# A change to a kernel

A Trainium2 kernel in raw Bass. Each change is traced through the code before it is run; then its result is given, and at the end why.

## The inputs

From the reference program:

~~~python
kernel_name = 'mk_vit_tower_d1_tok_img768_r4_7cfedf'
~~~

The reference program's inputs, by name, type and shape:

~~~text
x: float32 [64, 12, 224, 224]
L0_tok_channel_weights: float32 [12, 192]
L0_attn_w_qkv: float32 [192, 576]
L0_attn_w_proj: float32 [192, 192]
L0_attn_b_proj: float32 [192]
L0_ffn_router_w: float32 [8, 192]
L0_ffn_w1: float32 [8, 192, 768]
L0_ffn_b1: float32 [8, 768]
L0_ffn_w2: float32 [8, 768, 192]
L0_ffn_b2: float32 [8, 192]
~~~

## The kernel

This version passes the check below. Parts that the changes do not touch are left out, as marked.

~~~python
from contextlib import ExitStack
import numpy as np
import concourse.bass as bass
from concourse import mybir
ALU = mybir.AluOpType
ACT = mybir.ActivationFunctionType
F32 = mybir.dt.float32
F32R = mybir.dt.float32r
BF16 = mybir.dt.bfloat16
I32 = mybir.dt.int32
U32 = mybir.dt.uint32
AX = mybir.AxisListType
B, C, IMG, PATCH = 64, 12, 224, 16
G = IMG // PATCH
NTOK = G * G
E = 192
HEADS, HD = 12, 16
NE, FF = 8, 768
EPS = 1e-5
IPS = 4
STEPS = B // IPS
# ... lines 22 to 26 left out
U = C + 1
NF = U * (U + 1) // 2
# ... lines 29 to 34 left out
RES = E + NE
ROW = E + NE + 1
T = 512
# ... lines 38 to 45 stand in the diff
IDLE = NE * CAP
CHUNKS = 14
XSLOTS = 7
HALVES = 2
SUMS = NSUM // (CHUNKS * HALVES)
TILES_PER_STEP = 3
PRO = 4
WIDE = 2
MIDDLE = (STEPS - PRO + WIDE) * TILES_PER_STEP
TU = TP // 2
TAIL = 7
TILES = MIDDLE + TAIL * TILES_PER_STEP
for _s in range(PRO, STEPS):
    assert 2 * NTOK * IPS * _s - T * (TILES_PER_STEP * (_s - PRO + 1) + 1) > NE * (T - 1)
assert 2 * NTOK * IPS * (PRO - 1) - T > NE * (T - 1)
assert 2 * TOKENS - T * (MIDDLE - 1) > NE * (T - 1)
assert 2 * TOKENS - T * MIDDLE + NE * (128 * TU - 1) < 128 * TU * (TILES - MIDDLE + 1)
# ... lines 63 to 71 left out
def constants():
    c = np.zeros((128, CONSTS), np.float32)
    def put(name, a, rows):
        o, w = _C[name]
        c[:rows, o:o + w] = np.asarray(a, np.float32).reshape(rows, w)
    put("ident", np.eye(128), 128)
    w = IPS * C
    put("mixinit", np.eye(w, 2 * w), w)
    put("spread", np.tile(np.eye(C), (1, IPS)), C)
    put("block", np.kron(np.eye(IPS), np.ones((C, C))), w)
    first = np.zeros((U, NF))
    second = np.zeros((U, NF))
    once = np.ones(NF)
    for i in range(U):
        for k in range(i, U):
            f = FOFF[i] + k - i
            first[i, f] = second[k, f] = 1
            if i == k:
                once[f] = 0.5
    put("self", np.concatenate([first * once, second], 1), U)
    put("selg", np.concatenate([first * once, second, second * once, first], 1), U)
    e00 = np.zeros((U, U))
    e00[0, 0] = 1
    put("e00", e00, U)
    wv = np.zeros((U, HEADS, HV))
    wv[0, :, HD] = 1
    put("wvinit", wv, U)
    put("iota", np.tile(np.arange(NE), (128, 1)), 128)
    put("base", np.tile(np.arange(NE) * CAP, (128, 1)), 128)
    t = np.arange(NT)
    put("ids", (t % IPS) * NTOK + (t // IPS) * TOK + np.arange(TOK)[:, None], TOK)
    put("tri", np.arange(TOK)[:, None] < np.where(np.arange(128) < TOK, np.arange(128), 0), TOK)
    pad = np.arange(TOKENS, TOKENS + T, dtype=np.int32).reshape(128, TP)
    return c, pad
# ... lines 106 to 128 stand in the diff
        def sb(name, shape, dt=F32):
            return ctx.enter_context(nc.sbuf_tensor(name, shape, dt))
        def sem(name):
            return ctx.enter_context(nc.semaphore(name))
        ps = ctx.enter_context(nc.psum_tensor("ps", [128, 8, 512], F32))
# ... lines 134 to 143 left out
        pad = sb("pad", [128, TP, ROW])
# ... lines 145 to 180 left out
        rows = sb("rows", [TOK, NT, ROW])
# ... lines 182 to 186 left out
        pick = sb("pick", [128, 8])
        hotE = sb("hotE", [128, 3, NE])
        tmpE = sb("tmpE", [128, NE])
# ... lines 190 to 204 stand in the diff
        gate = sb("gate", [128, 3, TP])
        ys = sb("ys", [128, 3, TP, E])
        def part_of(t):
            flat = t.rearrange("p a b -> p (a b)") if len(t.shape) == 3 else t.rearrange("p a b c -> p (a b c)")
            used = [0]
            def view(rows, *dims):
                n = int(np.prod(dims))
# ... lines 212 to 216 left out
        in_hid, in_xr = part_of(hid[:]), part_of(xr[:])
        repeat = in_hid(IPS * C, IPS * C * 8)
        resT = in_hid(KH, 4, KA)
# ... lines 220 to 222 left out
        afac = in_xr(NF, 2, 2 * NF).rearrange("p a (b f) -> p a b f", b=2)
        cws, cwc, rts = in_xr(C, E), in_xr(C, E), in_xr(NE, E)
        b2f = in_xr(NE, 2, E)
# ... lines 226 to 232 stand in the diff
        d_cst, d_cw, d_w, d_b2, d_pad = sem("d_cst"), sem("d_cw"), sem("d_w"), sem("d_b2"), sem("d_pad")
        d_x = [sem(f"d_x{i}") for i in range(XSLOTS)]
# ... lines 235 to 241 stand in the diff
            "dve": ["copies", "cwc", "router", "cwT", "rtT", "gram", "wide", "mix", "mixg", "b2", "amat"]
                   + [f"score{h}" for h in range(HEADS)] + ["score"],
            "act": ["resT", "logits", "values", "qk", "bmat"] + [f"factors{h}" for h in range(HEADS)],
# ... lines 245 to 247 left out
        s_set = {e: sem(f"set_{e}") for e in SETUP}
        def given(engine, name, ins):
            ins.then_inc(s_set[engine], 1)
        def set_wait(eng, engine, name):
            eng.wait_ge(s_set[engine], SETUP[engine].index(name) + 1)
        s_dve = sem("dve_step")
        s_dvs = sem("dve_setup")
        s_dvp = sem("dve_pick")
        s_dvg = sem("dve_gate")
        s_pooled = sem("pooled")
        s_mix = sem("mix_ready")
        s_phi = sem("phi_ready")
        s_g, s_phT = sem("moments_ready"), sem("phiT_turned")
        s_gts, s_phTs = sem("moments_copied"), sem("phiT_copied")
        s_gw, s_gws = sem("gw_ready"), sem("gw_copied")
        s_u, s_us = sem("u_ready"), sem("u_copied")
        s_num, s_att = sem("num_ready"), sem("att_ready")
        s_turn, s_tA, s_tB = sem("att_turned"), sem("attT_by_act"), sem("attT_by_dve")
        s_res, s_h1 = sem("residual_ready"), sem("residual_copied")
        s_gap, s_th, s_norm = sem("gap_ready"), sem("tanh_ready"), sem("rows_normalised")
        s_mask, s_rank = sem("mask_ready"), sem("rank_ready")
        s_slots = sem("slots_ready")
        s_pick = sem("tile_picked")
# ... lines 271 to 277 stand in the diff
        s_avail = sem("lists_counted")
        s_waits = sem("waits_passed")
        s_ends = sem("list_ends_ready")
        NUMB, TURN, RESB = (1, 2, 0, 1), (2, 0, 1, 2), (0, 1, 2, 0)
        USES = ("M0", "M1", "M2", "X0", "M3", "X1", "M4", "M5")
        def bank(b, name):
            return 3 + (len(USES) * b + USES.index(name)) % 3
        in_tail = [False]
        at_end = [False]
        def groups(j):
            if isinstance(j, int):
                return TP if j < MIDDLE else TU
# ... lines 290 to 294 left out
        def adds_before(j):
            if groups(j) == TP:
                return j * (16 * TP) + 16 * TP
            return (j - MIDDLE) * (16 * TU) + 16 * TP * (MIDDLE + 1)
        def factors(h):
            return ps[0:NF, 3 + h % FB, 0:4 * NF].rearrange("p (a b f) -> p b a f", a=2, b=2)
        now = [0, -1]
        def loads_to(ahead, each):
            return (now[0] + (now[1] + ahead) // TILES_PER_STEP) * each + each
        wv3 = const("wvinit", U).rearrange("p (h v) -> p h v", h=HEADS)
        outv = out[0:TOKENS].rearrange("(b h p) e -> b p h e", h=2, p=TOK)
        def tiles_do(eng, handlers, s=None, i=None, with_tiles=True, with_step=True, pooling=True, last=False):
            part = 0
            lists = [LAST if last else STEP_ALONE]
            if with_tiles:
                lists = TAIL_ORDER if at_end[0] else ORDER
# ... lines 311 to 317 stand in the diff
                                                   *([int(name[before + 1:])] if name[before + 1:] else []))
                    elif name[0] == "P":
                        if with_step and pooling and "P" in handlers:
                            handlers["P"](s, part)
                        part += 1
                    elif with_step:
                        stage, quarter = (name.split(".") + [""])[0:2] if name[0] != "Q" else ("Q", name[1:])
                        if stage in handlers:
                            handlers[stage](s, *([int(quarter)] if quarter else []))
        def schedule(eng, handlers, before_tail=None):
            tiles_do(eng, handlers, s=0, with_tiles=False)
            with eng.Fori(1, PRO - 1) as s:
                tiles_do(eng, handlers, s=s, with_tiles=False)
            tiles_do(eng, handlers, s=PRO - 1, with_tiles=False, last=True)
            with eng.Fori(PRO, STEPS - 1) as s:
                tiles_do(eng, handlers, s=s, i=s - PRO)
            s = STEPS - 1
            tiles_do(eng, handlers, s=s, i=s - PRO, pooling=False)
            if before_tail:
                before_tail()
            at_end[0] = True
            for i in range(WIDE):
                tiles_do(eng, handlers, i=i + MIDDLE // TILES_PER_STEP - WIDE, with_step=False)
            in_tail[0] = True
            with eng.Fori(0, TAIL) as i:
                tiles_do(eng, handlers, i=i + MIDDLE // TILES_PER_STEP, with_step=False)
            in_tail[0] = at_end[0] = False
        def after_first(s):
            return not isinstance(s, int) or s > 0
        def later(stage):
            return lambda s, *a: stage(s, *a) if after_first(s) else None
        def wait_first(eng, signal, value):
            eng.wait_ge(signal, value)
            eng.sem_inc(s_waits, 1)
        block = ctx.enter_context(nc.Block())
        @block.sync
        def _(sp):
            sp.dma_start(cst[:], consts).then_inc(d_cst, 16)
            def load_chunk(s, k):
                sp.dma_start(xbuf[:, k % XSLOTS].rearrange("p h n w -> p (h n w)"),
                             x[bass.ds(s * (CHUNKS * 128) + k * 128, 128)]).then_inc(d_x[k % XSLOTS], 16)
            weights = [
                (wqkv, w_qkv.rearrange("(h p) f -> p h f", p=KH)),
                (resA[:, 0:E], w_proj[0:KA]), (resB[0:E - KA, 0:E], w_proj[KA:E]),
                (resB[E - KA:E - KA + C, 0:E], cw),
                (resB[E - KA + C:KB, 0:E], b_proj.rearrange("(a e) -> a e", a=1)),
                (b2f[:, 0, :], b2), (padi[:], padids),
            ]
            for dst, src in ((cws[:], cw), (rts[:], router)):
# ... lines 367 to 376 left out
            set_wait(sp, "pool", "pad")
            sp.dma_start(rows_d[IDLE:IDLE + T].rearrange("(p n) c -> p n c", n=TP), pad[:]).then_inc(d_pad, 16)
            sp.dma_start(out[TOKENS:TOKENS + T].rearrange("(p n) c -> p n c", n=TP),
                         pad[:, :, 0:E]).then_inc(d_pad, 16)
# ... lines 381 to 386 stand in the diff
                if p % HALVES == HALVES - 1 and (k < CHUNKS or steps_left[0]):
                    sp.wait_ge(s_pooled, s * PARTS + PARTS + p + 1)
                    load_chunk(s + 1 + k // CHUNKS, k % CHUNKS)
            def load_rows(j, buf, listed, first=False):
                wait_first(sp, s_pick, j + 1)
                row = sp.value_load(seli[0:1, buf, 1:2], min_val=0, max_val=IDLE)
                if not first:
                    wait_first(sp, s_xt, j * 2 - 2)
# ... lines 395 to 397 left out
                g = groups(j)
                sp.dma_start(xr[:, buf, 0:g], rows_d[bass.ds(row, 128 * g)]
                             .rearrange("(p n) c -> p n c", n=g)).then_inc(d_rows[buf], 16)
# ... lines 401 to 416 stand in the diff
                load_rows(j + 2, (b + 2) % 3, listed[0])
            def J(j, b):
                load_w1(j + 2, (b + 2) % 3)
            def S10(s):
                if isinstance(s, int) and s < PRO - 1:
                    for e in range(s * NE // (PRO - 1), (s + 1) * NE // (PRO - 1)):
                        sp.dma_start(w2a[:, e].rearrange("p m f -> p (m f)"), w2[e]).then_inc(d_w2, 16)
                sp.wait_ge(s_h1, s * IPS + IPS)
                for hf in range(2):
                    sp.dma_start(outv[bass.ds(s * IPS, IPS), :, hf].rearrange("b p e -> p b e"),
                                 h1s[:, hf * IPS:(hf + 1) * IPS, 0:E]).then_inc(d_h1, 16)
            def G4(s):
                for j in range(2):
                    load_rows(j, j, PRO - 1, first=True)
                    load_w1(j, j, first=True)
            handlers = {"P": P, "L": L, "J": J, "S10": S10, "G4": G4}
# ... lines 433 to 442 left out
            for e in range(NE):
                end = sp.value_load(endi[0:1, e:e + 1], min_val=e * CAP,
                                    max_val=e * CAP + TOKENS)
                sp.dma_start(rows_d[bass.ds(end, T)].rearrange("(p n) c -> p n c", n=TP), pad[:]).then_inc(d_pad, 16)
            sp.wait_ge(d_pad, 32 + 16 * NE)
            listed[0] = STEPS
            at_end[0] = True
            for i in range(WIDE):
                tiles_do(sp, handlers, i=i + MIDDLE // TILES_PER_STEP - WIDE, with_step=False)
            in_tail[0] = True
            with sp.Fori(0, TAIL) as i:
                tiles_do(sp, handlers, i=i + MIDDLE // TILES_PER_STEP, with_step=False)
            in_tail[0] = at_end[0] = False
            sp.wait_ge(d_add, adds_before(TILES))
# ... lines 457 to 464 stand in the diff
            given("pool", "zeros", nc.gpsimd.memset(pad[:], 0.0))
            nc.gpsimd.memset(phi[:, :, 0:1], 1.0)
            nc.gpsimd.memset(att[:, :, ATT - 1:ATT], 1.0)
            nc.gpsimd.memset(mask[:], 0.0)
# ... lines 469 to 474 stand in the diff
            given("pool", "pad", nc.gpsimd.tensor_copy(pad[:, :, ROW - 1:ROW].bitcast(I32), padi[:].unsqueeze(2)))
            def Q(s, q):
                if q == 0:
                    wait_first(pool, s_norm, s * 4 + 4)
                    wait_first(pool, s_slots, s + 1)
                for t in (2 * q, 2 * q + 1):
                    for k in range(2):
                        pool.indirect_dma_start(
                            rows_d, bass.IndirectOffsetOnAxis(ap=sloti[:, k * NT + t:k * NT + t + 1], axis=0),
                            rows[:, t, :], None).then_inc(d_scat, 16)
            def A(j, b):
# ... lines 486 to 488 left out
                pool.wait_ge(s_idx, j + 1)
                wait_first(pool, s_ys, j * TP + 2 * TP)
                for n in range(g):
# ... lines 492 to 515 stand in the diff
            act.sem_inc(s_ys, TP)
            act.sem_inc(s_hT, 2)
            set_wait(act, "pe", "turned_res")
            turned = ps[0:KH, 1, 0:4 * KA].rearrange("p (a k) -> p a k", a=4)
            copy(resT[:, 0:2, :], turned[:, 0:2, :])
            given("act", "resT", copy(resT[:, 2:4, 0:KB], turned[:, 2:4, 0:KB]))
            set_wait(act, "pe", "logits")
            copy(resA[:, E:RES], ps[0:KA, 3, 0:NE])
            given("act", "logits", copy(resB[:, E:RES], ps[0:KB, 3, NE:2 * NE]))
            set_wait(act, "pe", "values")
            given("act", "values", copy(wv3[:, :, 0:HD], ps[0:U, 4, 0:E].rearrange("p (h d) -> p h d", h=HEADS)))
            set_wait(act, "pe", "qk")
            given("act", "qk", copy(qk[:].rearrange("p a h u -> p (a h u)"), ps[0:HD, 5, 0:2 * HEADS * U]))
            def S3(s):
                act.wait_ge(s_g, s + 1)
                copy(gts[:].rearrange("p i f -> p (i f)"), ps[0:U, 0, 0:IPS * NF]).then_inc(s_gts, 1)
                act.wait_ge(s_phT, s + 1)
                copy(phiT[:].rearrange("p (a b) -> p a b", a=2), ps[0:NF, 1:3, 0:IPS * TOK]).then_inc(s_phTs, 1)
            def S4(s):
                act.wait_ge(s_gw, s + 1)
                copy(gws[:].rearrange("p (a b) v -> p a (b v)", a=2), ps[0:NF, 0:2, 0:2 * NV]).then_inc(s_gws, 1)
            def S5(s):
# ... lines 538 to 540 left out
                copy(us[:, 0:hh].rearrange("p h i v -> p (h i v)"), ps[0:NF, 2, 0:w])
                copy(us[:, hh:HEADS].rearrange("p h i v -> p (h i v)"), ps[0:NF, 0, 0:w]).then_inc(s_us, 1)
            def S7(s, g):
                act.wait_ge(s_turn, s * 4 + 2 * g + 1)
                copy(attA[:, g * IPS * TOK:(g + 1) * IPS * TOK],
                     ps[0:KA, TURN[2 * g], 0:IPS * TOK]).then_inc(s_tA, 1)
            def S8(s, q):
# ... lines 548 to 551 left out
                copy(h1s[:, 2 * q:2 * q + 2, :],
                     ps[0:TOK, RESB[q], 0:2 * RES].rearrange("p (a r) -> p a r", a=2)).then_inc(s_h1, 1)
            def V(s, q):
# ... lines 555 to 559 left out
                for t in (2 * q, 2 * q + 1):
                    last = nc.scalar.activation(rows[:, t, 0:E], h1s[:, t, 0:E], ACT.Identity,
                                                bias=shift2[:, t:t + 1], scale=rstd2[:, t:t + 1])
                last.then_inc(s_norm, 1)
# ... lines 564 to 592 stand in the diff
                g = groups(j)
                for i in range(g):
                    if i == 0 and g == TP:
                        act.wait_ge(s_y, j + 1)
                    elif i == g - 2:
# ... lines 598 to 611 stand in the diff
                M(0, 0, 1)
            set_wait(act, "pe", "bmat")
            given("act", "bmat", copy(bmat.rearrange("p (a b) f -> p a (b f)", b=2), ps[0:U, 0:6, 0:4 * NF]))
            for h in range(HEADS):
                set_wait(act, "pe", f"factors{h}")
                if h >= 2:
                    set_wait(act, "dve", f"score{h - 2}")
                given("act", f"factors{h}", copy(afac[:, h % 2], factors(h)[:, 1]))
                if h == 1:
# ... lines 621 to 628 stand in the diff
            ident = const("ident")
            pe.sem_inc(s_n, 3)
            def turn(dst, src):
                n = src.shape[0]
                return nc.tensor.transpose(dst, src, ident[0:n, 0:n])
            set_wait(pe, "dve", "router")
            for hf in range(2):
                cols = slice(hf * KH, (hf + 1) * KH)
                turn(ps[0:KH, 0, hf * C:(hf + 1) * C], cwc[:, cols])
                last = turn(ps[0:KH, 0, 64 + hf * NE:64 + (hf + 1) * NE], rts[:, cols])
            given("pe", "turned", last)
            set_wait(pe, "pool", "fills")
            set_wait(pe, "dve", "cwT")
            for hf in range(2):
                last = mm(ps[0:C, 2, 0:C], cwT[:, hf, 1:U], cwT[:, hf, 1:U], start=hf == 0, stop=hf == 1)
            given("pe", "gram", last)
            set_wait(pe, "dve", "gram")
            given("pe", "wide", mm(ps[0:C, 2, 64:64 + IPS * C], gram[:, 0:C], const("spread", C),
                                   start=True, stop=True))
            set_wait(pe, "dve", "wide")
            given("pe", "blocks", mm(ps[0:IPS * C, 2, 128:128 + IPS * C], const("spread", C), gram[:, C:C + IPS * C],
                                     start=True, stop=True))
            set_wait(pe, "dve", "mix")
            for g in range(GROUPS):
                last = mm(ps[:, 7, g * 2 * IPS * C:(g + 1) * 2 * IPS * C], repeat[:, g * 128:(g + 1) * 128], mix,
# ... lines 654 to 656 left out
            for hf in range(2):
                cols = slice(hf * KH, (hf + 1) * KH)
                turn(ps[0:KH, 1, hf * KA:hf * KA + KA], resA[:, cols])
                last = turn(ps[0:KH, 1, (2 + hf) * KA:(2 + hf) * KA + KB], resB[:, cols])
            given("pe", "turned_res", last)
            set_wait(pe, "dve", "rtT")
            set_wait(pe, "act", "resT")
            for r, k in ((0, KA), (1, KB)):
                for hf in range(2):
                    last = mm(ps[0:k, 3, r * NE:(r + 1) * NE], resT[:, 2 * r + hf, 0:k], rtT[:, hf, :],
                              start=hf == 0, stop=hf == 1)
            given("pe", "logits", last)
            for hf in range(2):
                last = mm(ps[0:U, 4, 0:E], cwT[:, hf, :], wqkv[:, hf, 2 * E:3 * E], start=hf == 0, stop=hf == 1)
            given("pe", "values", last)
            for a in range(2):
                for h in range(HEADS):
                    o = (a * HEADS + h) * U
                    for hf in range(2):
                        last = mm(ps[0:HD, 5, o:o + U], wqkv[:, hf, a * E + h * HD:a * E + (h + 1) * HD],
                                  cwT[:, hf, :], start=hf == 0, stop=hf == 1)
            given("pe", "qk", last)
            set_wait(pe, "act", "qk")
            for h in range(HEADS):
                last = mm(ps[0:U, 6, h * U:(h + 1) * U], qk[:, 0, h, :], qk[:, 1, h, :], start=True, stop=True)
            given("pe", "amat", last)
            def S1(s):
# ... lines 684 to 690 left out
            def S3(s):
                pe.wait_ge(s_phi, s + 1)
                for i in range(IPS):
                    for hf in range(2):
                        t = hf * IPS + i
                        last = mm(ps[0:U, 0, i * NF:(i + 1) * NF], phi[:, t, 0:U], phi[:, t, :],
                                  start=hf == 0, stop=hf == 1)
                last.then_inc(s_g, 1)
                for t in range(NT):
                    last = turn(ps[0:NF, 1 + t // IPS, (t % IPS) * TOK:(t % IPS + 1) * TOK], phi[:, t, :])
                last.then_inc(s_phT, 1)
            def S4(s):
                pe.wait_ge(s_gts, s + 1)
                pe.wait_ge(s_phTs, s + 1)
                for i in range(IPS):
                    last = mm(ps[0:NF, i // 2, (i % 2) * NV:(i % 2 + 1) * NV], gts[:, i, :],
                              const("wvinit", U), start=True, stop=True)
                last.then_inc(s_gw, 1)
            def S5(s):
                pe.wait_ge(s_gws, s + 1)
                for h in range(HEADS):
                    w = IPS * HV
                    bank, o = (2, h) if h < HEADS // 2 else (0, h - HEADS // 2)
                    last = mm(ps[0:NF, bank, o * w:(o + 1) * w].rearrange("p (i v) -> p i v", i=IPS),
                              score[:, h, :], gws[:, :, h * HV:(h + 1) * HV], start=True, stop=True)
                last.then_inc(s_u, 1)
            def S6(s, q):
                if q == 0:
                    pe.wait_ge(s_us, s + 1)
                elif q == 3:
                    pe.wait_ge(s_att, s * 4 + 1)
                for t in (2 * q, 2 * q + 1):
                    last = mm(ps[0:TOK, NUMB[q], (t % 2) * NV:(t % 2 + 1) * NV],
# ... lines 724 to 726 left out
            def S7(s, g):
                for c in range(2):
# ... lines 729 to 732 left out
                    for i in range(IPS):
                        last = turn(ps[0:w, TURN[k], i * TOK:(i + 1) * TOK], att[:, g * IPS + i, o:o + w])
                    last.then_inc(s_turn, 1)
            def S8(s, q):
# ... lines 737 to 740 left out
                for t in (2 * q, 2 * q + 1):
                    o = ps[0:TOK, RESB[q], (t % 2) * RES:(t % 2 + 1) * RES]
                    mm(o, attA[:, t * TOK:(t + 1) * TOK], resA[:], start=True, stop=False)
                    last = mm(o, attB[:, t * TOK:(t + 1) * TOK], resB[:], start=False, stop=True)
                last.then_inc(s_res, 1)
            def S9(s):
                pe.wait_ge(s_mask, s + 1)
                w = (NT + 1) * NE
                mm(ps[:, 2, 0:w], tri[:], mask[:], start=True, stop=False)
                for k in range(1, NT + 1):
# ... lines 751 to 788 stand in the diff
                    cols = slice(n * 128, (n + 1) * 128)
# ... lines 790 to 796 stand in the diff
                        last.then_inc(s_y, 1)
                last.then_inc(s_n, 1)
            def G2(s):
                now[:] = [0, -1]
                X(-1, -1, 0, first=True)
# ... lines 802 to 807 stand in the diff
            set_wait(pe, "dve", "amat")
            for h in range(HEADS):
                last = mm(ps[0:U, h // 2, (h % 2) * 2 * NF:(h % 2 + 1) * 2 * NF], amat[:, h, :],
                          const("self", U), start=True, stop=True)
            given("pe", "bmat", last)
            set_wait(pe, "act", "bmat")
            set_wait(pe, "dve", "mixg")
            S1(0)
            selg = const("selg", U)
            for h in range(HEADS):
                if h >= FB:
                    set_wait(pe, "dve", f"score{h - FB}")
                for k in range(4):
                    last = mm(ps[0:NF, 3 + h % FB, k * NF:(k + 1) * NF], selg[:, k * NF:(k + 1) * NF],
                              bmat[:, h, (k % 2) * NF:(k % 2 + 1) * NF], start=True, stop=True)
                given("pe", f"factors{h}", last)
                if h == 4:
                    S3(0)
                elif h == 9:
                    S4(0)
            set_wait(pe, "dve", "score")
            schedule(pe, {"S1": later(S1), "S3": later(S3), "S4": later(S4), "S5": S5, "S6": S6, "S7": S7, "S8": S8,
                          "S9": S9, "M": M, "X": X, "N": N, "G2": G2, "G3": G3})
        @block.vector
        def _(dve):
# ... lines 833 to 842 left out
            def bc(ap, n):
                return ap.unsqueeze(len(ap.shape)).to_broadcast(list(ap.shape) + [n])
            def P(s, p, first=False):
                k, h = p // HALVES, p % HALVES
                if p == 0 and not first:
# ... lines 848 to 850 left out
                V.tensor_reduce(red[:, p * SUMS:(p + 1) * SUMS], xbuf[:, k % XSLOTS, h], AX.X,
# ... lines 852 to 859 left out
            def pool_first(n):
                for _ in range(n):
                    P(-1, next(pooled), first=True)
            dve.wait_ge(d_cst, 16)
            V.tensor_copy(repeat.rearrange("p (k u) -> p k u", u=8),
                          const("ident", IPS * C)[:, 0:IPS * C].unsqueeze(2).to_broadcast([IPS * C, IPS * C, 8]))
            V.tensor_copy(base[:], const("base"))
            V.tensor_copy(cons[:], const("base"))
            V.tensor_copy(ids[:], const("ids", TOK))
            given("dve", "copies", V.tensor_copy(tri[:], const("tri", TOK)))
            dve.wait_ge(d_cw, 32)
            link(V.tensor_reduce(small[:, 0:1], cws[:], AX.X, ALU.add))
            link(V.tensor_scalar(small[:, 1:2], small[:, 0:1], -1.0 / E, None, ALU.mult))
            given("dve", "cwc", V.tensor_scalar(cwc[:], cws[:], small[:, 1:2], None, ALU.add))
            link(V.tensor_reduce(smallr[:, 0:1], rts[:], AX.X, ALU.add))
            link(V.tensor_scalar(smallr[:, 1:2], smallr[:, 0:1], -1.0 / E, None, ALU.mult))
            given("dve", "router", V.tensor_scalar(rts[:], rts[:], smallr[:, 1:2], None, ALU.add))
            pool_first(1)
            set_wait(dve, "pe", "turned")
            given("dve", "cwT", V.tensor_copy(cwT[:, :, 1:U], ps[0:KH, 0, 0:2 * C].rearrange("p (a c) -> p a c", a=2)))
            given("dve", "rtT", V.tensor_copy(rtT[:], ps[0:KH, 0, 64:64 + 2 * NE].rearrange("p (a c) -> p a c", a=2)))
            pool_first(1)
            set_wait(dve, "pe", "gram")
            given("dve", "gram", V.tensor_scalar(gram[:, 0:C], ps[0:C, 2, 0:C], 1.0 / E, None, ALU.mult))
            set_wait(dve, "pe", "wide")
            given("dve", "wide", V.tensor_copy(gram[:, C:C + IPS * C], ps[0:C, 2, 64:64 + IPS * C]))
            set_wait(dve, "pe", "blocks")
# ... lines 887 to 889 left out
            set_wait(dve, "pe", "mixg")
# ... lines 891 to 895 left out
            link(V.tensor_tensor(b2f[:, 1], b2f[:, 0], b2s[:, 0], ALU.subtract))
            link(V.tensor_copy(b2s[:, 1], b2f[:, 1]))
            link(V.tensor_tensor(b2f[:, 0], b2f[:, 1], b2s[:, 1], ALU.subtract))
            given("dve", "b2", V.tensor_copy(b2s[:, 2], b2f[:, 0]))
# ... lines 900 to 912 left out
            def S2(s):
# ... lines 914 to 921 left out
                mark(V.tensor_reduce(var1[:], prod[:], AX.X, ALU.add))
# ... lines 923 to 932 left out
            def S6(s, q):
# ... lines 934 to 941 left out
            def S7(s, g):
# ... lines 943 to 945 left out
            def S8(s, q):
# ... lines 947 to 951 left out
            def S10(s):
# ... lines 953 to 967 left out
            def R(s):
# ... lines 969 to 972 left out
            def S11(s):
# ... lines 974 to 985 left out
            def S9(s):
                dve.wait_ge(s_rank, s + 1)
                own(s)
                mark(V.tensor_tensor(pos[:].rearrange("p (t e) -> p t e", t=NT),
                                ps[0:TOK, 2, 0:NT * NE].rearrange("p (t e) -> p t e", t=NT),
                                base[0:TOK].unsqueeze(1).to_broadcast([TOK, NT, NE]), ALU.add))
# ... lines 992 to 994 left out
                mark(V.tensor_tensor(hotw[:].rearrange("p (k t) e -> p k (t e)", k=2),
                                     hot[:].rearrange("p (k t) e -> p k (t e)", k=2),
                                     pos[:].unsqueeze(1).to_broadcast([TOK, 2, NT * NE]), ALU.mult))
                own(s)
                mark(V.tensor_reduce(slotf[:], hotw[:], AX.X, ALU.add))
# ... lines 1000 to 1006 left out
            def S1(s):
# ... lines 1008 to 1010 left out
            def L(j, b):
                nb = (b + 2) % 3
# ... lines 1013 to 1016 left out
                then(V.tensor_tensor(pend[:], avail[:], cons[:], ALU.subtract), alone=True)
# ... lines 1018 to 1021 left out
                then(V.tensor_scalar(hotE[:, nb], const("iota"), pick[:, 0:1], None, ALU.is_equal))
                then(V.tensor_tensor(tmpE[:], hotE[:, nb], cons[:], ALU.mult))
                V.tensor_reduce(pick[:, 2:3], tmpE[:], AX.X, ALU.add)
                then(V.scalar_tensor_tensor(out=cons[:], in0=hotE[:, nb], scalar=float(128 * groups(j + 2)), in1=cons[:],
# ... lines 1026 to 1029 left out
                V.tensor_copy(seli[0:1, nb, 0:1], pick[0:1, 0:1])
                V.tensor_copy(seli[0:1, nb, 1:2], pick[0:1, 4:5]).then_inc(s_pick, 1)
                assert pos_["pick"] == links["pick"], pos_
            def X(j, b, q, first=False):
# ... lines 1034 to 1042 stand in the diff
                    mark(V.tensor_tensor(gmul[:, 0:g], xr[:, nb, 0:g, E:E + NE],
                                         hotE[:, nb].unsqueeze(1).to_broadcast([128, g, NE]), ALU.mult), "gate")
                    pos_["gate"] = 1
# ... lines 1046 to 1064 stand in the diff
                g = groups(j + 1)
                V.tensor_copy(ridx[:, nb, 0:g].unsqueeze(2),
                              xr[:, nb, 0:g, ROW - 1:ROW].bitcast(I32)).then_inc(s_idx, 1)
            def G0(s):
                count_rows(1)
                L(-2, -2)
                L(-1, -1)
            def G2(s):
                now[:] = [0, -1]
                primed.append(True)
                X(-1, -1, 0, first=True)
                X(-1, -1, 1)
                I(-1, -1)
# ... lines 1078 to 1081 left out
            set_wait(dve, "pe", "amat")
            given("dve", "amat", V.scalar_tensor_tensor(
                out=amat[:], in0=ps[0:U, 6, 0:HEADS * U].rearrange("p (h u) -> p h u", h=HEADS), scalar=HD ** -0.5,
                in1=const("e00", U).unsqueeze(1).to_broadcast([U, HEADS, U]), op0=ALU.mult, op1=ALU.add))
            set_wait(dve, "pool", "fills")
            pool_first(PARTS - 12)
            S2(0)
            for h in range(HEADS):
                if h in (2, 4, 6, 8, 10):
                    for _ in range(3 if h == 2 else 1):
                        P(0, n_early[0])
                        n_early[0] += 1
                set_wait(dve, "act", f"factors{h}")
                if h:
                    set_wait(dve, "dve", f"score{h - 1}")
                link(V.tensor_tensor(atmp[:], factors(h)[:, 0], afac[:, h % 2], ALU.mult))
                given("dve", f"score{h}", V.tensor_tensor(score[:, h, :], atmp[:, 0], atmp[:, 1], ALU.add))
            set_wait(dve, "dve", f"score{HEADS - 1}")
            given("dve", "score", V.tensor_scalar(score[0:1, :, 0:1], score[0:1, :, 0:1], 0.5, None, ALU.add))
            def P_left(s, p):
# ... lines 1102 to 1112 stand in the diff
    nc = bacc.Bacc("TRN2", target_bir_lowering=False, num_devices=1)
    arrays, args = {}, []
    def give(name, a):
        arrays[name] = np.ascontiguousarray(a)
        args.append(nc.dram_tensor(name, arrays[name].shape, mybir.dt.from_np(arrays[name].dtype),
# ... lines 1118 to 1127 stand in the diff
            a = a.reshape(STEPS, GROUPS, 16, G, 8, 2, G, PATCH).transpose(0, 2, 4, 1, 3, 6, 5, 7)
            a = a.reshape(STEPS, 128, CHUNKS, HALVES * SUMS * EIGHTH).transpose(0, 2, 1, 3)
            a = a.reshape(STEPS * CHUNKS * 128, HALVES * SUMS * EIGHTH)
        give(name, a)
    for name, a in zip(("consts", "padids"), constants()):
        give(name, a)
    args.append(nc.dram_tensor("result", (TOKENS + T, E), F32, kind="ExternalOutput").ap())
    vit_layer(nc, *args)
    got = run(nc, [arrays], core_ids=[0]).results[0]["result"]
    return got[:TOKENS].reshape(B, NTOK, E)
~~~

## The check

Each version is built for the chip and then run in the instruction-level simulator with its race detector on. The run must end, and the outputs must be finite and agree with the reference within bounds. A version can fail by a data race, a semaphore race, a deadlock, NaN or inf, wrong values, a read of memory that it has not written, or a refusal by the build. The simulator fills memory that was never written with NaN and refuses most reads of bytes that still belong to an earlier tile. The race detector takes semaphore waits and drains, with what follows from them, as order. Queue order serves between TensorE's matmuls and transposes, except in the row-tile case below; on another engine it does not order a compute instruction's write after an earlier compute instruction's read, whatever the distance. It also counts as data races, when nothing orders them, two engines on one PSUM bank and 32-partition quadrant, reads included; two matmuls from different row tiles of one tiling mode into one bank and quadrant; and two Pool instructions in which different Q7 cores both read or both write the same 16 partitions, the cores being counted from each operand's start partition. A wait on an engine's compute instruction covers its earlier compute instructions. Most reads of SBUF or PSUM bytes last written under another tensor's name are refused, padding included.

## Change 1, to the kernel above

~~~diff
--- before.py
+++ after.py
@@ -38,8 +38,7 @@
 TP = T // 128
 MC = FF // 128
 KH = E // 2
-KB1 = E - 128
-HF = FF // 2
+KC = E - 128 + 1
 FB = 5
 TOKENS = B * NTOK
 CAP = TOKENS + T
@@ -106,23 +105,23 @@
 STEP_ALONE = """S1 S2 P P S3 P P P P P P P P P P P S4 S5 P P P P S6.0 S6.1 S6.2 S6.3 S7.0 P P S7.1 S8.0 S8.1 S8.2 P S8.3 P
     S10 R V.0 V.1 V.2 P V.3 P P S11 P S9 Q0 Q1 P P Q2 P Q3""".split()
 ORDER = [
-    """S1 P P L J M2 S2 P N0 N1 N2 X0 M3 W0 N3 P P X1 P S3 S4 P I M4 M5 W1 P P Y N4 S5 N5""".split(),
-    """M0 M1 M2 X0 S6.0 P S6.1 N0 N1 S6.2 P M3 X1 N2 P N3 W0 P S6.3 S7.0 <A S7.1 P P S8.0 L M4 M5 J S8.1 P P W1 P P""".split(),
-    """M0 S8.2 S8.3 S10 R <A P <N4 <N5 <Y M1 M2 <I W0 V.0 S11 N0 P X0 M3 V.1 S9 N1 V.2 N2 Q0 P V.3 X1 W1 M4 Q1 Q2 P
+    """S1 P P L J M2 S2 P N0 N1 N2 X0 M3 N3 P P X1 P S3 S4 P I M4 M5 P P Y N4 S5 N5""".split(),
+    """M0 M1 M2 X0 S6.0 P S6.1 N0 N1 S6.2 P M3 X1 N2 P N3 P S6.3 S7.0 <A S7.1 P P S8.0 L M4 M5 J S8.1 P P P P""".split(),
+    """M0 S8.2 S8.3 S10 R <A P <N4 <N5 <Y M1 M2 <I V.0 S11 N0 P X0 M3 V.1 S9 N1 V.2 N2 Q0 P V.3 X1 M4 Q1 Q2 P
        Q3 L P I P M5""".split(),
     """M0 <A <Y <N3 <N4 <N5 <J P P P M1""".split(),
 ]
 LAST = """P S1 S2 S3 P P P P P P P P P S4 S5 P P P G0 S6.0 S6.1 S6.2 S6.3 S7.0 P S7.1 P G4 P P S8.0 S8.1 S8.2 S8.3 S10
-    R V.0 V.1 V.2 P V.3 P P P S11 P G2 G1 S9 Q0 P Q1 Q2 Q3 P G3 P P P P""".split()
+    R V.0 V.1 V.2 P V.3 P P P S11 P G2 S9 Q0 P Q1 Q2 Q3 P G3 P P P P""".split()
 TAIL_ORDER = [
-    """N0 M2 X0 W0 M3 X1 L J N1 M4 M5 W1""".split(),
-    """M0 M1 <N2 <Y M2 <N3 <N4 <N5 <I N0 N1 X0 M3 L X1 N2 J M4 I W0 W1 M5 <A N3 N4 N5""".split(),
-    """M0 <Y <A M1 M2 X0 W0 N0 M3 X1 N1 M4 M5 N2 L J A N3 N4 I W1 N5 Y""".split(),
+    """N0 M2 X0 M3 X1 L J N1 M4 M5""".split(),
+    """M0 M1 <N2 <Y M2 <N3 <N4 <N5 <I N0 N1 X0 M3 L X1 N2 J M4 I M5 <A N3 N4 N5""".split(),
+    """M0 <Y <A M1 M2 X0 N0 M3 X1 N1 M4 M5 N2 L J A N3 N4 I N5 Y""".split(),
     """M0 M1""".split(),
 ]
 PARTS = CHUNKS * HALVES
 assert STEP_ALONE.count("P") == sum(o.count("P") for o in ORDER) == LAST.count("P") == PARTS
-def vit_layer(nc, x, cw, w_qkv, w_proj, b_proj, router, w1, b1, w2, b2, consts, padids, out):
+def vit_layer(nc, x, cw, w_qkv, w_proj, b_proj, router, w1, w2, b2, consts, padids, out):
     rows_d = nc.dram_tensor("rows_d", [IDLE + T, ROW], F32, kind="Internal").ap()
     b2_d = nc.dram_tensor("b2_d", [NE, 3, E], BF16, kind="Internal").ap()
     with ExitStack() as ctx:
@@ -190,15 +189,12 @@
         seli = sb("seli", [1, 3, 2], I32)
         avail = sb("avail", [128, NE])
         xr = sb("xr", [128, 3, TP, ROW])
-        w1r = sb("w1r", [128, 3, 2, 2, HF])
-        w1h = sb("w1h", [128, 2, FF], F32R)
-        w1l = sb("w1l", [128, 2, FF], F32R)
+        w1a = sb("w1a", [128, 3, FF])
+        w1b = sb("w1b", [KC, 3, FF])
         w2a = sb("w2a", [128, NE, MC, E])
-        b1s = sb("b1s", [128, 3, MC])
-        b2t = sb("b2t", [128, 3, E], BF16)
-        xh = sb("xh", [128, 3, T], F32R)
-        xl = sb("xl", [128, 3, T], F32R)
-        xb = sb("xb", [128, 3, T], F32R)
+        b2t = sb("b2t", [128, NE, E], BF16)
+        xa = sb("xa", [128, 3, T])
+        xb = sb("xb", [KC, 3, T])
         hid = sb("hid", [128, 3, T])
         ridx = sb("ridx", [128, 3, TP], I32)
         gmul = sb("gmul", [128, TP, NE])
@@ -226,7 +222,7 @@
         gram, cwT, rtT = in_xr(C, C + IPS * C), in_xr(KH, 2, U), in_xr(KH, 2, NE)
         pos = prod[:].rearrange("p t c -> p (t c)")[:, 0:NT * NE]
         bmat = ys[0:U].rearrange("p a n e -> p (a n e)")[:, 0:HEADS * 2 * NF].rearrange("p (h f) -> p h f", h=HEADS)
-        wqkv = w1r[0:KH].rearrange("p b q a f -> p (b q a f)")[:, 0:2 * 3 * E].rearrange("p (a f) -> p a f", a=2)
+        wqkv = w1a[0:KH].rearrange("p b f -> p (b f)")[:, 0:2 * 3 * E].rearrange("p (a f) -> p a f", a=2)
         def const(name, rows=128):
             o, w = _C[name]
             return cst[0:rows, o:o + w]
@@ -235,7 +231,6 @@
         d_h1, d_scat, d_add = sem("d_h1"), sem("d_scat"), sem("d_add")
         d_rows = [sem(f"d_rows{i}") for i in range(3)]
         d_w1 = [sem(f"d_w1_{i}") for i in range(3)]
-        d_late = [sem(f"d_late{i}") for i in range(3)]
         d_w2 = sem("d_w2")
         SETUP = {
             "pool": ["zeros", "fills", "pad"],
@@ -271,7 +266,6 @@
         s_free = sem("adds_landed")
         s_idx = sem("row_numbers_kept")
         s_xt, s_xa, s_xd = sem("rows_turned"), sem("xT_by_act"), sem("xT_by_dve")
-        s_w1h, s_w1l = sem("w1_high_ready"), sem("w1_low_ready")
         s_h, s_hT = sem("hidden_ready"), sem("hidden_gelu")
         s_n, s_y, s_ys = sem("chunk_added"), sem("y_ready"), sem("y_scaled")
         s_gate = sem("gate_ready")
@@ -311,7 +305,7 @@
             for b, names in enumerate(lists):
                 for name in names:
                     before = name[0] == "<"
-                    if name[before] in "LJKMWXNYAI":
+                    if name[before] in "LJMXNYAI":
                         if with_tiles and name[before] in handlers:
                             now[:] = [i, b - before]
                             handlers[name[before]](i * TILES_PER_STEP + b - before, (b - before) % 3,
@@ -381,6 +375,8 @@
             set_wait(sp, "dve", "b2")
             sp.dma_start(b2_d, b2s[:]).then_inc(d_b2, 16)
             sp.wait_ge(d_b2, 16)
+            set_wait(sp, "pool", "fills")
+            sp.dma_start(b2t[0:3], b2_d.rearrange("e k c -> k e c")).then_inc(d_b2, 16)
             sp.wait_ge(d_pad, 32)
             def P(s, p):
                 k = p // HALVES + XSLOTS
@@ -401,16 +397,11 @@
             def load_w1(j, buf, first=False):
                 e = sp.value_load(seli[0:1, buf, 0:1], min_val=0, max_val=NE - 1)
                 if not first:
-                    wait_first(sp, s_w1l, 2 * j - 3)
-                    wait_first(sp, s_hT, j * MC - 2 * MC + 2)
-                for q, landed in enumerate((d_w1[buf], d_late[buf])):
-                    sp.dma_start(w1r[:, buf, q].rearrange("p a f -> p (a f)"),
-                                 w1[bass.ds(e, 1), :, q * 2 * HF:(q + 1) * 2 * HF]
-                                 .rearrange("b p f -> p (b f)")).then_inc(landed, 16)
-                sp.dma_start(b1s[:, buf], b1[bass.ds(e, 1)]
-                             .rearrange("b p m -> p (b m)")).then_inc(d_late[buf], 16)
-                sp.dma_start(b2t[0:3, buf], b2_d[bass.ds(e, 1)]
-                             .rearrange("b k c -> k (b c)")).then_inc(d_late[buf], 16)
+                    wait_first(sp, s_h, j * MC - 2 * MC)
+                sp.dma_start(w1a[:, buf], w1[bass.ds(e, 1), 0:128]
+                             .rearrange("b p f -> p (b f)")).then_inc(d_w1[buf], 16)
+                sp.dma_start(w1b[:, buf], w1[bass.ds(e, 1), 128:128 + KC]
+                             .rearrange("b p f -> p (b f)")).then_inc(d_w1[buf], 16)
             listed = [None]
             steps_left = [True]
             def L(j, b):
@@ -457,8 +448,7 @@
             for buf in range(3):
                 loads = (TILES + 4 - buf) // 3
                 sp.wait_ge(d_rows[buf], 16 * loads)
-                sp.wait_ge(d_w1[buf], 16 * loads)
-                sp.wait_ge(d_late[buf], 48 * loads)
+                sp.wait_ge(d_w1[buf], 32 * loads)
         @block.gpsimd
         def _(pool):
             pool.sem_inc(s_free, 2)
@@ -469,6 +459,7 @@
             nc.gpsimd.memset(ones[:], 1.0)
             nc.gpsimd.memset(cwT[:, :, 0:1], 0.0)
             nc.gpsimd.memset(b2t[:], 0.0)
+            nc.gpsimd.memset(xb[KC - 1:KC], 1.0)
             given("pool", "fills", nc.gpsimd.memset(rstd1[:], 1.0))
             pool.wait_ge(d_w, 16 * 7)
             set_wait(pool, "pool", "zeros")
@@ -492,24 +483,13 @@
                     pool.indirect_dma_start(
                         out, bass.IndirectOffsetOnAxis(ap=ridx[:, b, n:n + 1], axis=0),
                         ys[:, b, n, :], None, compute_op=ALU.add).then_inc(d_add, 16)
-            def W(j, b, q):
-                if at_end[0]:
-                    return
-                nb = (b + 1) % 3
-                cols = slice(q * FF // 2, (q + 1) * FF // 2)
-                pool.wait_ge(s_w1h, j * 2 + 3 + q)
-                nc.gpsimd.tensor_tensor(w1l[:, :, cols], w1r[:, nb, q], w1h[:, :, cols].bitcast(F32),
-                                        ALU.subtract).then_inc(s_w1l, 1)
             def G0(s):
                 wait_first(pool, d_pad, 32)
                 for n in range(TP):
                     pool.indirect_dma_start(
                         out, bass.IndirectOffsetOnAxis(ap=padi[:, n:n + 1], axis=0),
                         pad[:, n, 0:E], None, compute_op=ALU.add).then_inc(d_add, 16)
-            def G1(s):
-                W(-1, -1, 0)
-                W(-1, -1, 1)
-            schedule(pool, {"Q": Q, "A": A, "W": W, "G0": G0, "G1": G1})
+            schedule(pool, {"Q": Q, "A": A, "G0": G0})
         @block.scalar
         def _(act):
             copy = nc.scalar.copy
@@ -564,29 +544,16 @@
             def M(j, b, m):
                 act.wait_ge(s_h, j * MC + m + 1)
                 act.wait_ge(s_n, j * MC + m + 1)
-                if m == 0:
-                    act.wait_ge(d_late[b % 3], loads_to(0, 48))
                 g = groups(j)
-                nc.scalar.activation(hid[:, m % 3, 0:128 * g], ps[:, bank(b, f"M{m}"), 0:128 * g], ACT.Gelu,
-                                     bias=b1s[:, b, m:m + 1]).then_inc(s_hT, 1)
-            def W(j, b, q, first=False):
-                nb = (b + 1) % 3
-                cols = slice(q * FF // 2, (q + 1) * FF // 2)
-                if not first:
-                    act.wait_ge(s_h, j * MC + 3 * q + 3)
-                if q == 0:
-                    act.wait_ge(d_w1[nb], loads_to(1, 16))
-                else:
-                    act.wait_ge(d_late[nb], loads_to(1, 48))
-                copy(w1h[:, :, cols], w1r[:, nb, q]).then_inc(s_w1h, 1)
+                nc.scalar.activation(hid[:, m % 3, 0:128 * g], ps[:, bank(b, f"M{m}"), 0:128 * g],
+                                     ACT.Gelu).then_inc(s_hT, 1)
             def X(j, b, q):
+                if q == 1:
+                    return
                 nb = (b + 1) % 3
                 g = groups(j + 1)
-                act.wait_ge(s_xt, j * 2 + q + 3)
-                if q == 0:
-                    copy(xh[:, nb, 0:128 * g], ps[:, bank(b, "X0"), 0:128 * g]).then_inc(s_xa, 1)
-                else:
-                    copy(xb[KB1:128, nb, 0:128 * g], ps[KB1:128, bank(b, "X1"), 0:128 * g]).then_inc(s_xa, 1)
+                act.wait_ge(s_xt, j * 2 + 3)
+                copy(xa[:, nb, 0:128 * g], ps[:, bank(b, "X0"), 0:128 * g]).then_inc(s_xa, 1)
             def Y(j, b):
                 act.wait_ge(s_gate, j + 1)
                 act.wait_ge(s_free, j + 1)
@@ -598,14 +565,9 @@
                         act.wait_ge(s_n, j * MC + MC + 3)
                     nc.scalar.activation(ys[:, b, i, :], yout(g, b, i), ACT.Copy,
                                          scale=gate[:, b, i:i + 1]).then_inc(s_ys, TP // g)
-            def G1(s):
-                now[:] = [0, -1]
-                W(-1, -1, 0, first=True)
-                W(-1, -1, 1, first=True)
             def G2(s):
                 now[:] = [0, -1]
                 X(-1, -1, 0)
-                X(-1, -1, 1)
             def G3(s):
                 now[:] = [0, 0]
                 M(0, 0, 0)
@@ -621,8 +583,8 @@
                     S3(0)
                 elif h == 7:
                     S4(0)
-            schedule(act, {"S3": later(S3), "S4": later(S4), "S5": S5, "S7": S7, "S8": S8, "V": V, "M": M, "W": W,
-                           "X": X, "Y": Y, "G1": G1, "G2": G2, "G3": G3})
+            schedule(act, {"S3": later(S3), "S4": later(S4), "S5": S5, "S7": S7, "S8": S8, "V": V, "M": M,
+                           "X": X, "Y": Y, "G2": G2, "G3": G3})
         @block.tensor
         def _(pe):
             mm = nc.tensor.matmul
@@ -751,38 +713,34 @@
                     last = mm(ps[:, 2, k * NE:w], ones[0:TOK], mask[:, 0:w - k * NE], start=False, stop=k == NT)
                 last.then_inc(s_rank, 1)
             def M(j, b, m):
-                if m % 3 == 0:
-                    pe.wait_ge(s_w1l, j * 2 + 1 + m // 3)
                 if m == 0:
-                    pe.wait_ge(s_xd, j * 2 + 2)
+                    pe.wait_ge(d_w1[b % 3], loads_to(0, 32))
+                    pe.wait_ge(s_xa, j + 1)
+                    pe.wait_ge(s_xd, j + 1)
                 elif m == 4:
-                    pe.wait_ge(s_xd, j * 2 + 3)
+                    pe.wait_ge(s_xa, j + 2)
                 else:
                     pe.wait_ge(s_hT, j * MC + {1: 1, 2: 2, 3: 4, 5: 6}[m])
                 g = groups(j)
                 cols = slice(m * 128, (m + 1) * 128)
-                parts = [(w1h[:, 0, cols], xh[:, b, 0:128 * g]), (w1h[:, 0, cols], xl[:, b, 0:128 * g]),
-                         (w1l[:, 0, cols], xh[:, b, 0:128 * g]), (w1h[:, 1, cols], xb[:, b, 0:128 * g]),
-                         (w1l[:, 1, cols], xb[:, b, 0:128 * g])]
-                for i, (w, r) in enumerate(parts):
-                    last = mm(ps[:, bank(b, f"M{m}"), 0:128 * g], w, r, start=i == 0, stop=i == len(parts) - 1)
-                last.then_inc(s_h, 1)
+                o = ps[:, bank(b, f"M{m}"), 0:128 * g]
+                mm(o, w1a[:, b, cols], xa[:, b, 0:128 * g], start=True, stop=False)
+                mm(o, w1b[:, b, cols], xb[:, b, 0:128 * g], start=False, stop=True).then_inc(s_h, 1)
             def X(j, b, q, first=False):
                 nb = (b + 1) % 3
                 if q == 0:
                     pe.wait_ge(d_rows[nb], loads_to(1, 16))
                 if not first:
                     pe.wait_ge(s_hT, j * MC + (3, 5)[q])
+                lo, hi = ((0, 128), (128, ROW - 1))[q]
                 for n in range(groups(j + 1)):
-                    last = turn(ps[:, bank(b, f"X{q}"), n * 128:(n + 1) * 128], xr[:, nb, n, q * KB1:q * KB1 + 128])
+                    last = turn(ps[0:hi - lo, bank(b, f"X{q}"), n * 128:(n + 1) * 128], xr[:, nb, n, lo:hi])
                 last.then_inc(s_xt, 1)
             expert = {}
             def N(j, b, m):
                 if m == 0:
                     expert[b % 3] = pe.value_load(seli[0:1, b % 3, 0:1], min_val=0, max_val=NE - 1)
                 w = w2a[:, bass.ds(expert[b % 3], 1), m, :].rearrange("p a f -> p (a f)")
-                if m == 0:
-                    pe.wait_ge(d_late[b % 3], loads_to(0, 48))
                 pe.wait_ge(s_hT, j * MC + m + 3)
                 g = groups(j)
                 for n in range(g):
@@ -790,7 +748,7 @@
                     if m == 0 and n % 2 == 0:
                         pe.wait_ge(s_ys, j * TP + (n + 2 if g == TP else 0))
                         mm(ps[:, ybank(g, b, n), 0:2 * E].rearrange("p (a e) -> p a e", a=2), ones[:],
-                           b2t[:, b, :].unsqueeze(1).to_broadcast([128, 2, E]), start=True, stop=False)
+                           b2t[:, bass.ds(expert[b % 3], 1), :].to_broadcast([128, 2, E]), start=True, stop=False)
                     last = mm(yout(g, b, n), hid[:, m % 3, cols], w, start=False,
                               stop=m == MC - 1 and n % 2 == 1)
                     if m == MC - 1 and n == 1 and g == TP:
@@ -802,6 +760,7 @@
                 X(-1, -1, 1, first=True)
             def G3(s):
                 pe.wait_ge(d_w2, 16 * NE)
+                pe.wait_ge(d_b2, 32)
                 now[:] = [0, 0]
                 M(0, 0, 0)
                 M(0, 0, 1)
@@ -1034,9 +993,6 @@
                 nb = (b + 1) % 3
                 g = groups(j + 1)
                 if q == 0:
-                    dve.wait_ge(s_xa, j * 2 + 3)
-                    V.tensor_tensor(xl[:, nb, 0:128 * g], ps[:, bank(b, "X0"), 0:128 * g],
-                                    xh[:, nb, 0:128 * g].bitcast(F32), ALU.subtract).then_inc(s_xd, 1)
                     dve.wait_ge(d_rows[nb], loads_to(1, 16))
                     if not first:
                         dve.wait_ge(s_gate, j + 1)
@@ -1046,19 +1002,9 @@
                     own(j + 1, "gate")
                     V.tensor_reduce(gate[:, nb, 0:g], gmul[:, 0:g], AX.X, ALU.add).then_inc(s_gate, 1)
                 else:
-                    dve.wait_ge(s_xa, j * 2 + 4)
-                    V.tensor_tensor(xb[0:KB1, nb, 0:128 * g], ps[KB1:128, bank(b, "X1"), 0:128 * g],
-                                    xb[KB1:128, nb, 0:128 * g].bitcast(F32), ALU.subtract).then_inc(s_xd, 1)
-            def W(j, b, q):
-                if not at_end[0]:
-                    return
-                nb = (b + 1) % 3
-                cols = slice(q * FF // 2, (q + 1) * FF // 2)
-                if isinstance(j, int) and j == MIDDLE - WIDE * TILES_PER_STEP and q == 0:
-                    dve.wait_ge(s_w1l, j * 2 + 2)
-                dve.wait_ge(s_w1h, j * 2 + 3 + q)
-                V.tensor_tensor(w1l[:, :, cols], w1r[:, nb, q], w1h[:, :, cols].bitcast(F32),
-                                ALU.subtract).then_inc(s_w1l, 1)
+                    dve.wait_ge(s_xt, j * 2 + 4)
+                    V.tensor_copy(xb[0:KC - 1, nb, 0:128 * g],
+                                  ps[0:KC - 1, bank(b, "X1"), 0:128 * g]).then_inc(s_xd, 1)
             def I(j, b):
                 nb = (b + 1) % 3
                 dve.wait_ge(s_free, j + 2)
@@ -1102,11 +1048,11 @@
                 if after_first(s) or p >= n_early[0]:
                     P(s, p)
             schedule(dve, {"P": P_left, "S1": later(S1), "S2": later(S2), "S6": S6, "S7": S7, "S8": S8, "S10": S10, "R": R,
-                           "S11": S11, "S9": S9, "L": L, "X": X, "I": I, "W": W, "G0": G0, "G2": G2},
+                           "S11": S11, "S9": S9, "L": L, "X": X, "I": I, "G0": G0, "G2": G2},
                      before_tail=list_ends)
     return nc
 _INS = ["x", "L0_tok_channel_weights", "L0_attn_w_qkv", "L0_attn_w_proj", "L0_attn_b_proj", "L0_ffn_router_w",
-        "L0_ffn_w1", "L0_ffn_b1", "L0_ffn_w2", "L0_ffn_b2"]
+        "L0_ffn_w1", "L0_ffn_w2", "L0_ffn_b2"]
 def kernel(**inputs):
     import concourse.bacc as bacc
     from concourse.bass_utils import run_bass_kernel_spmd as run
@@ -1118,10 +1064,8 @@
                                    kind="ExternalInput").ap())
     for name in _INS:
         a = np.asarray(inputs[name])
-        if name == "L0_ffn_b1":
-            a = a.reshape(NE, MC, 128).transpose(0, 2, 1)
-        elif name == "L0_ffn_w1":
-            a = np.concatenate([a, a[:, 128:]], 1).reshape(NE, 2, 128, 2, HF).transpose(0, 2, 3, 1, 4).reshape(NE, 128, 2 * FF)
+        if name == "L0_ffn_w1":
+            a = np.concatenate([a, np.asarray(inputs["L0_ffn_b1"])[:, None]], 1)
         elif name == "L0_ffn_w2":
             a = a.reshape(NE, MC, 128, E).transpose(0, 2, 1, 3).reshape(NE, 128, MC * E)
         elif name == "x":
~~~

### Trace

1. Hunks in order.
- Constants: `KB1` and `HF` go; `KC = E - 128 + 1` = 65.
- Orders: every `W` entry and `G1` go.
- Signature: `b1` goes.
- Buffers: `w1a` [128,3,768], `w1b` [65,3,768], `b2t` [128,8,192] bf16, `xa` [128,3,512], `xb` [65,3,512], all F32 except `b2t`. The F32R tiles and `b1s` go.
- `wqkv` now views `w1a[0:96]`.
- `d_late`, `s_w1h`, `s_w1l` go; the stage letters lose K and W.
- SP: one load of `b2t[0:3]` after "fills", `d_b2` to 32. `load_w1` waits `s_h` and issues two DMAs on `d_w1[buf]`. Final wait is `32 * loads`.
- Pool: memset of `xb[64:65]` to 1; W and G1 go.
- ACT: M loses the bias and the `d_late` wait; W goes; X copies only q=0, into `xa`.
- PE: M has new waits and two matmuls; X turns columns 0:128 and 128:200; N indexes `b2t` by expert and loses the `d_late` wait; G3 waits `d_b2` 32.
- DVE: X q=0 loses the `xl` subtract; q=1 copies `ps[0:64]` of bank X1 to `xb[0:64]`; W goes.
- Host: `b1` is appended to `w1` as row 192.

2. Shapes and space. `w1` is [8,193,768]; rows 128:193 give 65, matching `w1b` and `xb`. `wqkv` needs 1152 columns of 2304. The q=1 turn has `ROW - 1` = 200, so 72 columns land in `ps[0:72]` from a 128-partition source. DVE takes rows 0:64, which are features 128:192; row 64 of `xb` is the ones row that meets `b1`. Bytes per partition before: 18432+6144+6144+72+1152+18432 = 50376. After: 9216+9216+3072+6144+6144 = 33792. Space shrinks.

3. First writers. `xb[64:65]` is set by Pool before "fills", and PE has `set_wait(pe, "pool", "fills")`. The operand starts at partition 64; its Pool neighbours write other tensors. `b2t` is zeroed before "fills", SP waits on that, and PE waits `d_b2` 32 in G3. SP waits for 16 before issuing the second DMA, so 32 means both landed. The source `k e c` is [3,8,192] with a contiguous last dim, bf16 to bf16.

4. Counts of `s_xa`, `s_xd`. Each now rises once per X(j): after X(j) both stand at j+2, with G2's X(-1) giving 1. PE M(j,0) waits j+1, which is X(j-1), the writer of buffer j%3. M(j,4) waits `s_xa` j+2, ACT's X(j,0). In every list X0 precedes M4, so no cycle arises.

5. Banks. With `bank = 3 + (8b + index) % 3`, at b=0: M0 3, M1 4, M2 5, X0 3, M3 4, X1 5, M4 3, M5 4; b=1 starts M0 at 5. Each use overwrites the use three places back.
- X0 over M0: waits `s_hT` 6j+3. ACT gives 2 at the start, so this is M0's gelu.
- M3 over M1: 6j+4. X1 over M2: 6j+5. M5 over M3: 6j+6.
- M4 over X0: only ACT reads X0 now, and `s_xa` j+2 covers it.
- M0(j+1) over X1(j): DVE's copy, `s_xd` j+2, waited.
- M1(j+1) over M4(j): 6(j+1)+1 = 6j+7, M4's gelu. M2 likewise over M5.
All eight are ordered.

6. Row tiles. The two matmuls of M have K=128 and K=65, both from partition 0, into one bank. They share the row start, so queue order serves. The first carries `start=True`.

7. Rewrites of `xa`, `xb`. X(j) writes buffer (j+1)%3, last read by PE M(j-2,5). ACT waits `s_xt` 2j+3 and DVE 2j+4, PE's turns X(j,0) and X(j,1), which follow M(j-2,5) on PE. A wait on those covers it.

8. `load_w1`. J(j) loads tile j+2 and waits `s_h` 6(j+2)-12 = 6j, all M matmuls through tile j-1, the last reader of buffer (j+2)%3. At j=0 the value is 0 and buffer 2 has no earlier reader. Does one semaphore for two DMAs mislead? PE waits the full 32 per load. For j=4, buffer 1: i=1, (1+0)*32+32 = 64, loads of tiles 1 and 4. The load of tile 7 is issued only after `s_h` 30, past that wait. G3's M(0,1) reads buffer 0 under M(0,0)'s wait. The `wqkv` alias lies in buffers 0 and 1, whose first loads come in G4 after `wait_first(sp, s_pick, ...)` on DVE, long past setup.

9. Waits lost with removed blocks include ACT's `s_h` and `d_w1`/`d_late` in W, ACT's `d_late` in M, PE's `s_w1l` and `d_late`, DVE's `s_xa` in X, SP's `s_w1l` and `s_hT`. DVE's gate path keeps `d_rows` and `s_gate`. Do any of these guard `seli`?

10. `seli[0:1, nb]` is written by DVE in L(j), nb = (b+2)%3, for tile j+2.
- PE reads it in N(j,0) by `value_load`. PE earlier waited `d_rows` in X(j-1,0), which follows SP's `s_pick` wait, so the read follows the write.
- L(j+1) rewrites slot j%3, the one N(j,0) reads. In `ORDER`, N0 of b=0 precedes X0 and X1 on PE, and DVE's X(j,1) waits `s_xt`, before L of b=1. For b=1, N0 precedes X1 too. For b=2, N0 comes before X0.
- In `TAIL_ORDER`, N0 precedes X1 for b=0 and b=1. For b=2 it is X0 N0 M3 X1, again before X1. DVE's wait on X1 holds everywhere.
- SP's read in `load_w1(j+2)`, slot (j+2)%3, is rewritten by L(j+3). PE M(j+2,0) waits that load, X(j+2,1) follows on PE, DVE waits it, then runs L(j+3). Ordered.

11. New register use. `b2t[:, bass.ds(expert, 1), :]` broadcast to [128,2,192] is a moving operand at a register offset, with partitions from dim 0 only and a 384-byte step, so bf16 alignment holds. The expert value comes from the same load that indexes `w2a`. It is read at m=0 only.

12. Deadlock from the new SP wait. J(j) needs M(j-1,5), which needs only loads issued earlier. `<J` in the fourth list is J of b=2, needing tile b=1, already done. The next b=0 tile's load came from J of b=1. The chain ends.

13. Values. The hidden layer is `w1a`ᵀ·`xa` + `w1b`ᵀ·`xb` in plain fp32, bias through the ones row, then Gelu: the same function. With g = TU only columns 0:256 are written and read. The lines that write `rows[:, :, E:E+NE]` are left out; the turned rows 64:72 are never copied on. Lines 290 to 294 and 486 to 488 are left out as well.

14. Weighing. No printed line shows a race, a miscount or an unwritten read. The riskiest new access is DVE's read of bank X1 against the next tile's M0, closed by `pe.wait_ge(s_xd, j + 1)`. The next is the overwrite of `w1a`, closed by `wait_first(sp, s_h, j * MC - 2 * MC)`. The version is forecast to pass.

Verdict before the run: it passes the check (chance of passing: 72 in 100).

### Result

The version failed with a data race.

~~~text
RaceCondition: Serialization hazard (Pool instruction with Q7 core 4 writing SBUF partitions 64-79 then Pool instruction with Q7 core 0 writing SBUF partitions 64-79): the earlier instruction is Pool instruction #11 and engine Pool is only synchronized with Pool instructions through #4 when the current instruction issues; two Q7 cores both reading, or both writing, the same 16 SBUF partitions at the same time can corrupt data and hang the Pool engine (seen on trn2 hardware). Make the Pool engine wait for the earlier instruction's completion before it issues the current one.
Earlier instruction:
I-1513 :  PL Memset out=[dt.bfloat16@b2t_set:[[1536, 128], [1, 1536]]] mode=Const constant=0 
Current instruction:
I-1514 :  PL Memset out=[dt.float32@xb_set+98304:[[1536, 1], [1, 1536]]] mode=Const constant=1065353216 
~~~

## Trying a fix

The earlier instruction, Pool #11 (I-1513), is `nc.gpsimd.memset(b2t[:], 0.0)` over 128 partitions: core 4 writes partitions 64-79. The current one, I-1514, is the added `nc.gpsimd.memset(xb[KC - 1:KC], 1.0)`. `KC` is 65, so its operand starts at partition 64 and core 0 serves that block. No wait stands between them; Pool is synchronized only through #4. Step 3 saw the start partition but looked only at tensor names, whereas the hazard goes by core and partition. The same line also meets later full-height Pool writes such as the `pad` copy, and likely `rstd1`. The repair can line up the cores with both neighbours. Filling `xb` from partition 0 does so in one place; waits would be needed on both sides. No other printed Pool compute operand starts above partition 0.

~~~diff
--- before.py
+++ after.py
@@ -460,5 +460,5 @@
             nc.gpsimd.memset(cwT[:, :, 0:1], 0.0)
             nc.gpsimd.memset(b2t[:], 0.0)
-            nc.gpsimd.memset(xb[KC - 1:KC], 1.0)
+            nc.gpsimd.memset(xb[:], 1.0)
             given("pool", "fills", nc.gpsimd.memset(rstd1[:], 1.0))
             pool.wait_ge(d_w, 16 * 7)
~~~

With the operand starting at partition 0, core 4 serves partition 64 here and in the neighbouring fills. The new overlap is `xb[0:64]`, which DVE later rewrites. DVE waits for "fills" before `S2(0)`, long before `X(-1, -1, 1)`, and PE waits for it too. The memset adds no semaphore count and no space. What remains is a fault that the early stop hid, perhaps in a left-out line; the printed waits around `gate`, `xa` and `w1a` hold. Chance of passing: 80 in 100.

The patched version passed the check.

The run confirms that filling `xb` from partition 0 clears the reported pair and that no second fault shows in this check; the patched version was not run on a chip. It cures the fault and keeps the whole change. It gives up only the one-row fill: rows 0 to 63 are written too, and VectorE overwrites them later. Waits before and after the one-row memset would be another repair, with more order.

## Why change 1 failed

The deciding rule is the check's own: two Pool instructions race, when nothing orders them, if different Q7 cores both read or both write the same 16 partitions, whatever tensor the bytes belong to. Before the change every printed Pool compute operand started at partition 0, so core and partitions always matched. The Trainium skill, GPSIMD Engine Reference, agrees that consecutive Pool instructions are no barrier between cores.

The trace in hindsight. Step 3 stood on the faulty line and closed it with "The operand starts at partition 64; its Pool neighbours write other tensors." It assumed that Pool instructions conflict only on shared bytes. The start partition that it had just named was enough to count the cores. Step 14 then wrongly found no race and left the memset out of the risky accesses.

Step 2's sum is right: 18432+6144+6144+72+1152+18432 = 50376, the last term being 3·6144 for `xh`, `xl` and `xb`. Step 6's "They share the row start" was not contradicted: those matmuls are unchanged in the patched version.

To carry over. When a change adds or moves a Pool compute instruction, count its Q7 cores from each operand's start partition. Then compare them with the Pool instructions that no wait or explicit drain orders against it: no two different cores may both read, or both write, the same 16 partitions, even in other tensors.
